# Causal masking and row maxima of the attention scores moved from TensorE plus a segmented reduce to fused VectorE add-and-max instructions

A Trainium2 kernel in raw Bass, reviewed for correctness before it was run.

## The reference

~~~python
import numpy as np
import jax
import jax.numpy as jnp
def _softmax(x, axis=-1):
    return jax.nn.softmax(x, axis=axis)
def _gelu(x):
    return jax.nn.gelu(x, approximate=True)
def _silu(x):
    return jax.nn.silu(x)
def _sigmoid(x):
    return jax.nn.sigmoid(x)
def _layernorm(x, axis=-1, eps=1e-05):
    m = jnp.mean(x, axis=axis, keepdims=True)
    v = jnp.var(x, axis=axis, keepdims=True)
    return (x - m) / jnp.sqrt(v + eps)
def _scatter_add(tgt, idx, src, axis=0):
    return tgt.at[idx].add(src)
def _segment_sum(src, seg, n):
    return jax.ops.segment_sum(src, seg, n)
kernel_name = 'mk_hybrid_d1_jaxref_r8_db9910'
def setup_inputs(seed: int=0):
    np.random.seed(seed)
    _w = jnp.asarray
    def _L0_attn_a_setup():
        import jax, jax.numpy as jnp
        import numpy as np
        D_MODEL = 256
        NUM_HEADS = 16
        DK = D_MODEL // NUM_HEADS
        key = jax.random.key(seed)
        kx, kq, kk, kv, ko = jax.random.split(key, 5)
        s = 1.0 / np.sqrt(D_MODEL)
        return {'x': jax.random.normal(kx, (4, 256, D_MODEL), dtype=jnp.float32), 'Wq': jax.random.normal(kq, (D_MODEL, D_MODEL), dtype=jnp.float32) * s, 'Wk': jax.random.normal(kk, (D_MODEL, D_MODEL), dtype=jnp.float32) * s, 'Wv': jax.random.normal(kv, (D_MODEL, D_MODEL), dtype=jnp.float32) * s, 'Wo': jax.random.normal(ko, (D_MODEL, D_MODEL), dtype=jnp.float32) * s}
    _L0_attn_a_in = _L0_attn_a_setup()
    def _L0_attn_b_setup():
        import jax, jax.numpy as jnp
        import numpy as np
        B, L, H, NH = (2, 256, 256, 16)
        K = H // NH
        EPS = 1e-05
        SCALE = K ** (-0.5)
        def _gla(q, k, v, g):
            def step(S, xs):
                q_t, k_t, v_t, g_t = xs
                S = jnp.exp(g_t)[:, :, None] * S + k_t[:, :, None] * v_t[:, None, :]
                o_t = jnp.einsum('bk,bkv->bv', q_t, S)
                return (S, o_t)
            S0 = jnp.zeros((q.shape[0], q.shape[2], v.shape[2]), dtype=q.dtype)
            xs = (jnp.swapaxes(q, 0, 1), jnp.swapaxes(k, 0, 1), jnp.swapaxes(v, 0, 1), jnp.swapaxes(g, 0, 1))
            _, o = jax.lax.scan(step, S0, xs)
            return jnp.swapaxes(o, 0, 1)
        key = jax.random.key(seed)
        k0, k1, k2, k3, k4 = jax.random.split(key, 5)
        std = 0.02
        return {'hidden_states': jax.random.normal(k0, (B, L, H), dtype=jnp.float32), 'Wq': jax.random.normal(k1, (K, H), dtype=jnp.float32) * std, 'Wk': jax.random.normal(k2, (K, H), dtype=jnp.float32) * std, 'Wog': jax.random.normal(k3, (H, H), dtype=jnp.float32) * std, 'Wig': jax.random.normal(k4, (H, H), dtype=jnp.float32) * std, 'g_weight': jnp.ones((H,), dtype=jnp.float32)}
    _L0_attn_b_in = _L0_attn_b_setup()
    def _L0_ffn_setup():
        import jax, jax.numpy as jnp
        import numpy as np
        HIDDEN = 256
        INTER = 1024
        COMPRESSION = 128.9
        def _n_ctrl(out_size, in_size):
            return max(16, int(out_size * in_size / COMPRESSION))
        def _catmull_rom_grid(n_ctrl, n_samples):
            t = np.linspace(0.0, n_ctrl - 1.0, n_samples, dtype=np.float64)
            i = np.clip(np.floor(t).astype(np.int64), 0, n_ctrl - 2)
            f = (t - i).astype(np.float32)
            idx = np.stack([np.clip(i + k, 0, n_ctrl - 1) for k in (-1, 0, 1, 2)], axis=0)
            return (jnp.asarray(idx.astype(np.int32)), jnp.asarray(f))
        def spline_reconstruct(control_points, out_size, in_size):
            n = out_size * in_size
            idx, f = _catmull_rom_grid(control_points.shape[0], n)
            p0, p1, p2, p3 = (control_points[idx[0]], control_points[idx[1]], control_points[idx[2]], control_points[idx[3]])
            f2 = f * f
            f3 = f2 * f
            w = 0.5 * (2.0 * p1 + (p2 - p0) * f + (2.0 * p0 - 5.0 * p1 + 4.0 * p2 - p3) * f2 + (3.0 * p1 - p0 - 3.0 * p2 + p3) * f3)
            return w.reshape(out_size, in_size)
        key = jax.random.key(seed)
        k0, k1, k2, k3 = jax.random.split(key, 4)
        hidden_states = jax.random.normal(k0, (4, 256, HIDDEN), dtype=jnp.float32)
        gate_cp = jax.random.normal(k1, (_n_ctrl(INTER, HIDDEN),), dtype=jnp.float32) * 0.02
        up_cp = jax.random.normal(k2, (_n_ctrl(INTER, HIDDEN),), dtype=jnp.float32) * 0.02
        down_cp = jax.random.normal(k3, (_n_ctrl(HIDDEN, INTER),), dtype=jnp.float32) * 0.02
        return {'hidden_states': hidden_states, 'gate_cp': gate_cp, 'up_cp': up_cp, 'down_cp': down_cp}
    _L0_ffn_in = _L0_ffn_setup()
    _d = {'L0_attn_a_x': _L0_attn_a_in['x'], 'L0_attn_a_Wq': _L0_attn_a_in['Wq'], 'L0_attn_a_Wk': _L0_attn_a_in['Wk'], 'L0_attn_a_Wv': _L0_attn_a_in['Wv'], 'L0_attn_a_Wo': _L0_attn_a_in['Wo'], 'L0_attn_b_Wq': _L0_attn_b_in['Wq'], 'L0_attn_b_Wk': _L0_attn_b_in['Wk'], 'L0_attn_b_Wog': _L0_attn_b_in['Wog'], 'L0_attn_b_Wig': _L0_attn_b_in['Wig'], 'L0_attn_b_g_weight': _L0_attn_b_in['g_weight'], 'L0_ffn_gate_cp': _L0_ffn_in['gate_cp'], 'L0_ffn_up_cp': _L0_ffn_in['up_cp'], 'L0_ffn_down_cp': _L0_ffn_in['down_cp']}
    _x0 = _d['L0_attn_a_x']
    _d['L0_attn_a_x'] = jax.random.normal(jax.random.fold_in(jax.random.key(seed), 1), (16, 256, 256), dtype=_x0.dtype)
    del _x0
    return _d
def reference(L0_attn_a_x, L0_attn_a_Wq, L0_attn_a_Wk, L0_attn_a_Wv, L0_attn_a_Wo, L0_attn_b_Wq, L0_attn_b_Wk, L0_attn_b_Wog, L0_attn_b_Wig, L0_attn_b_g_weight, L0_ffn_gate_cp, L0_ffn_up_cp, L0_ffn_down_cp):
    def _L0_attn_a_ref(x, Wq, Wk, Wv, Wo):
        import jax, jax.numpy as jnp
        import numpy as np
        D_MODEL = 256
        NUM_HEADS = 16
        DK = D_MODEL // NUM_HEADS
        B, S, D = x.shape
        H, dk = (NUM_HEADS, DK)
        q = (x @ Wq.T).reshape(B, S, H, dk).transpose(0, 2, 1, 3)
        k = (x @ Wk.T).reshape(B, S, H, dk).transpose(0, 2, 1, 3)
        v = (x @ Wv.T).reshape(B, S, H, dk).transpose(0, 2, 1, 3)
        scores = jnp.einsum('bhqd,bhkd->bhqk', q, k) / jnp.sqrt(jnp.float32(dk))
        causal = jnp.tril(jnp.ones((S, S), dtype=bool))
        scores = jnp.where(causal, scores, jnp.finfo(scores.dtype).min)
        probs = jax.nn.softmax(scores, axis=-1)
        attn = jnp.einsum('bhqk,bhkd->bhqd', probs, v)
        attn = attn.transpose(0, 2, 1, 3).reshape(B, S, D)
        return attn @ Wo.T
    def _L0_attn_b_ref(hidden_states, Wq, Wk, Wog, Wig, g_weight):
        import jax, jax.numpy as jnp
        import numpy as np
        B, L, H, NH = (2, 256, 256, 16)
        K = H // NH
        EPS = 1e-05
        SCALE = K ** (-0.5)
        def _gla(q, k, v, g):
            def step(S, xs):
                q_t, k_t, v_t, g_t = xs
                S = jnp.exp(g_t)[:, :, None] * S + k_t[:, :, None] * v_t[:, None, :]
                o_t = jnp.einsum('bk,bkv->bv', q_t, S)
                return (S, o_t)
            S0 = jnp.zeros((q.shape[0], q.shape[2], v.shape[2]), dtype=q.dtype)
            xs = (jnp.swapaxes(q, 0, 1), jnp.swapaxes(k, 0, 1), jnp.swapaxes(v, 0, 1), jnp.swapaxes(g, 0, 1))
            _, o = jax.lax.scan(step, S0, xs)
            return jnp.swapaxes(o, 0, 1)
        x = hidden_states
        q = x @ Wq.T
        k_sig = jax.nn.sigmoid(x @ Wk.T)
        q = jax.nn.silu(q) * SCALE
        gf = jax.nn.log_sigmoid(-k_sig)
        o = _gla(q, k_sig, x, gf)
        go = o @ Wog.T + x @ Wig.T
        rms = o * jax.lax.rsqrt(jnp.mean(o * o, axis=-1, keepdims=True) + EPS) * g_weight
        return rms * go * jax.nn.sigmoid(go)
    def _L0_ffn_ref(hidden_states, gate_cp, up_cp, down_cp):
        import jax, jax.numpy as jnp
        import numpy as np
        HIDDEN = 256
        INTER = 1024
        COMPRESSION = 128.9
        def _n_ctrl(out_size, in_size):
            return max(16, int(out_size * in_size / COMPRESSION))
        def _catmull_rom_grid(n_ctrl, n_samples):
            t = np.linspace(0.0, n_ctrl - 1.0, n_samples, dtype=np.float64)
            i = np.clip(np.floor(t).astype(np.int64), 0, n_ctrl - 2)
            f = (t - i).astype(np.float32)
            idx = np.stack([np.clip(i + k, 0, n_ctrl - 1) for k in (-1, 0, 1, 2)], axis=0)
            return (jnp.asarray(idx.astype(np.int32)), jnp.asarray(f))
        def spline_reconstruct(control_points, out_size, in_size):
            n = out_size * in_size
            idx, f = _catmull_rom_grid(control_points.shape[0], n)
            p0, p1, p2, p3 = (control_points[idx[0]], control_points[idx[1]], control_points[idx[2]], control_points[idx[3]])
            f2 = f * f
            f3 = f2 * f
            w = 0.5 * (2.0 * p1 + (p2 - p0) * f + (2.0 * p0 - 5.0 * p1 + 4.0 * p2 - p3) * f2 + (3.0 * p1 - p0 - 3.0 * p2 + p3) * f3)
            return w.reshape(out_size, in_size)
        gate_w = spline_reconstruct(gate_cp, INTER, HIDDEN)
        up_w = spline_reconstruct(up_cp, INTER, HIDDEN)
        down_w = spline_reconstruct(down_cp, HIDDEN, INTER)
        gate = jnp.einsum('bsh,ih->bsi', hidden_states, gate_w)
        up = jnp.einsum('bsh,ih->bsi', hidden_states, up_w)
        inter = jax.nn.silu(gate) * up
        return jnp.einsum('bsi,hi->bsh', inter, down_w)
    x = L0_attn_a_x
    x = x + _L0_attn_a_ref(_layernorm(x, axis=-1), L0_attn_a_Wq, L0_attn_a_Wk, L0_attn_a_Wv, L0_attn_a_Wo)
    x = x + _L0_ffn_ref(_layernorm(x, axis=-1), L0_ffn_gate_cp, L0_ffn_up_cp, L0_ffn_down_cp)
    x = x + _L0_attn_b_ref(_layernorm(x, axis=-1), L0_attn_b_Wq, L0_attn_b_Wk, L0_attn_b_Wog, L0_attn_b_Wig, L0_attn_b_g_weight)
    x = x + _L0_ffn_ref(_layernorm(x, axis=-1), L0_ffn_gate_cp, L0_ffn_up_cp, L0_ffn_down_cp)
    return x
_drawn_inputs = setup_inputs
def setup_inputs(seed=0):
    import zlib
    import numpy as np
    out = dict(_drawn_inputs(seed))
    spreads = {'L0_attn_b_g_weight': (1.0, 0.2)}
    factors = {'L0_attn_b_Wog': 2.934}
    for name, (base, spread) in spreads.items():
        noise = np.random.default_rng([zlib.crc32(name.encode()), seed]).standard_normal(out[name].shape)
        drawn = base * np.exp(spread * noise) if base else spread * noise
        out[name] = jnp.asarray(drawn.astype(out[name].dtype))
    for name, factor in factors.items():
        out[name] = (out[name] * factor).astype(out[name].dtype)
    return out
~~~

## The kernel before

This version passed the check below.

Parts that the change does not touch are left out, as marked.

~~~python
from contextlib import ExitStack
import numpy as np
import concourse.bass as bass
from concourse import mybir
ACT = mybir.ActivationFunctionType
ALU = mybir.AluOpType
AX = mybir.AxisListType
F32 = mybir.dt.float32
F32R = mybir.dt.float32r
BF16 = mybir.dt.bfloat16
P = 128
B = 16
S = 256
D = 256
NT = B * S // P
TB = S // P
CT = D // P
H = 16
DK = D // H
HH = 8
NP = H // 2
EPS = 1e-5
NEG = -3.0e38
INTER = 1024
MT = INTER // P
N_CTRL = 2033
WIN = 6
FRONT = 2
BACK = 3
N_CP = FRONT + N_CTRL + BACK
NF = 42
NFX = 3 * NF
NB = 14
XW = 388
KG = 16
NG = 7
GR = NG * KG
GROW = 2.0 ** 60
BIG = 3.0e38
LEAD = 2
LAG = 4
WDN = D + 4
HALF = 64
K_S = 3 * DK
K_ST = K_S + 2
PR = HH // 2
# ... lines 47 to 118 left out
def build(nc, x, a_wq, a_wk, a_wv, a_wo, b_wq, b_wk, b_wog, b_wig, g_weight, cpw_in, psi_in, feat_in, mom_in,
          windows, out):
    outer = ExitStack()
    with outer:
        def sb(name, shape, dt, where=outer):
            return where.enter_context(nc.sbuf_tensor(name, shape, dt))
        sems = {}
        def sem(name):
            sems[name] = outer.enter_context(nc.semaphore(name))
            return sems[name]
        bank = [outer.enter_context(nc.psum_tensor(f"bank{n}", [P, 512], F32)) for n in range(4)]
        pair_a = outer.enter_context(nc.psum_tensor("pair_a", [P, 2, 512], F32))
        pair_b = outer.enter_context(nc.psum_tensor("pair_b", [P, 2, 512], F32))
        bank_t, bank_p, bank_o, bank_y = bank
        prep_bank = bank + [pair_a[:, 0], pair_a[:, 1], pair_b[:, 0], pair_b[:, 1]]
        fill_bank = prep_bank[2:] + prep_bank[0:2]
        X = sb("X", [P, NT, D], F32)
        ident = sb("ident", [P, P], F32)
        ident16 = sb("ident16", [P, P], BF16)
        causal_neg = sb("causal_neg", [P, 2, P], BF16)
        half_neg = sb("half_neg", [P, 2, TB], F32)
        wog = sb("wog_hi", [P, CT, D], F32R), sb("wog_lo", [P, CT, D], F32R)
        wig = sb("wig_hi", [P, CT, D], F32R), sb("wig_lo", [P, CT, D], F32R)
        wqk_hi = sb("wqk_hi", [P, 2, CT, GR], F32R)
        wqk_lo = sb("wqk_lo", [P, 2, CT, GR], F32R)
        st = sb("st", [P, 2, TB, 6], F32)
        mv = sb("mv", [P, 2, TB, 2], F32)
        ve = sb("ve", [P, 2, TB], F32)
        rs = sb("rs", [P, 2, TB], F32)
        negm = sb("negm", [P, 2, TB], F32)
        nmr = sb("nmr", [P, 2, TB], F32)
        quarter = sb("quarter", [P, 1], F32)
        cst = sb("cst", [NFX, 2, MT, P], F32R)
        wd_hi = sb("wd_hi", [P, MT, D], F32R)
        wd_lo = sb("wd_lo", [P, MT, D], F32R)
# ... lines 154 to 161 left out
        psi = flat[:, 14 * D:14 * D + MT * NF * WIN].rearrange("p (m f w) -> p m f w", m=MT, f=NF)
        wdn = flat[:, 14 * D:14 * D + 8 * WDN].rearrange("p (q h d) -> p q h d", q=4, h=CT)
        with ExitStack() as at:
            wq, wk, wv = ((sb(n + "_hi", [P, CT, D], F32R, at), sb(n + "_lo", [P, CT, D], F32R, at))
                          for n in ("wq", "wk", "wv"))
            xn = sb("xn", [P, TB, D], F32, at)
            xT_hi = sb("xT_hi", [P, 2, CT, S], F32R, at)
            xT_lo = sb("xT_lo", [P, 2, CT, S], F32R, at)
            stage = sb("stage", [P, 2, 4, S], F32R, at)
            wo = sb("wo_hi", [P, CT, D], F32R, at), sb("wo_lo", [P, CT, D], F32R, at)
            cpw = sb("cpw", [P, 3, MT, WIN], F32, at)
            cx = sb("cx", [P, 2, MT, 3, NF], F32R, at)
            cd = sb("cd", [P, MT, NF], F32, at)
            stack = sb("stack", [P, 2, 2, PR, 2, S], F32R, at)
            V = sb("V", [P, 2, TB, H, 32], F32, at)
            mx = sb("mx", [P, 2, 2, PR, 3], F32, at)
            mx2 = sb("mx2", [P, 2, TB, HH], F32, at)
            mrow = sb("mrow", [HH, 2, 2, S], F32R, at)
            prob = sb("prob", [P, 4, 2, 3 * P], F32, at)
            oT = sb("oT", [P, 2, 2, S], F32, at)
            rden = sb("rden", [P, 2, TB, HH], F32, at)
            att = sb("att", [P, TB, D], F32, at)
            attT_hi = sb("attT_hi", [P, CT, S], F32R, at)
            attT_lo = sb("attT_lo", [P, CT, S], F32R, at)
        with ExitStack() as ft:
            xr = sb("xr", [P, 2 * TB, XW], F32, ft)
            xf = sb("xf", [P, CT, 2 * S], F32, ft)
            stk = sb("stk", [NFX, 2, 2 * S], F32R, ft)
            xe = sb("xe", [P, 2, 2 * TB, MT, 3, NF], F32R, ft)
            gact = sb("gact", [P, 2, 2 * S], F32, ft)
            inter = sb("inter", [P, 2, 2 * S], F32, ft)
# ... lines 193 to 219 left out
        wdx = nc.dram_tensor("wdx", [INTER + 1, D], F32, kind="Internal").ap()
# ... lines 221 to 227 left out
        s_ident = sem("ident_made")
        s_const = sem("constants_made")
        s_stack = sem("stack_rows_set")
        s_prep_ps, s_prep_hi, s_prep_lo = sem("prep_turned"), sem("prep_high"), sem("prep_low")
        s_gc, s_gload = sem("gla_constants_made"), sem("gla_constants_loaded")
        per = {}
        def counted(name, n):
            s = sem(name)
            per[s.name] = n
            return s
        a_bn, a_mv, a_ve = counted("a_bn", 2), counted("a_mv", 2), counted("a_ve", 1)
        a_xn = counted("a_xn", 2)
        a_xl = counted("a_xl", 1)
        a_qkl = counted("a_qkl", 2)
        a_mx = counted("a_mx", NP)
        a_m = counted("a_m", 4)
        a_mh, a_ml = counted("a_mh", 2), counted("a_ml", 2)
        a_rd, a_at = counted("a_rd", 2), counted("a_at", 2)
        a_atl = counted("a_atl", 1)
        a_res = counted("a_res", 1)
        by_dve = [a_bn, a_mv, a_ve, a_xn, a_xl, a_qkl, a_mx, a_m, a_mh, a_ml, a_rd, a_at, a_atl, a_res]
        a_rs, a_pm = counted("a_rs", 1), counted("a_pm", NP)
        by_pool = [a_rs, a_pm]
        a_xh, a_qkh = counted("a_xh", 1), counted("a_qkh", 2)
        a_v, a_e = counted("a_v", 1), counted("a_e", NP)
        a_o, a_ath = counted("a_o", 2), counted("a_ath", 1)
        by_act = [a_xh, a_qkh, a_v, a_e, a_o, a_ath]
        a_xT, a_qkp, a_vp = counted("a_xT", 1), counted("a_qkp", 2), counted("a_vp", 1)
        a_sp, a_mT, a_stp = counted("a_sp", NP), counted("a_mT", 2), counted("a_stp", NP)
        a_pv, a_ot, a_atT, a_y = counted("a_pv", NP), counted("a_ot", 2), counted("a_atT", 1), counted("a_y", 1)
        by_pe = [a_xT, a_qkp, a_vp, a_sp, a_mT, a_stp, a_pv, a_ot, a_atT, a_y]
        N_STACK = 6
        a_stk = [counted(f"a_stk{h}", 16 * N_STACK) for h in range(2)]
        a_md = [counted(f"a_md{h}", 64) for h in range(2)]
        passed_dve, passed_pool = sem("passed_dve"), sem("passed_pool")
        passed_act, passed_sp = sem("passed_act"), sem("passed_sp")
# ... lines 264 to 303 left out
        def upto(s, b, k):
            return per[s.name] * (b + LEAD) + k
        def mm3(pe, dst, l_hi, l_lo, r_hi, r_lo, first, last):
            pe.matmul(dst, l_hi, r_hi, start=first, stop=False)
            pe.matmul(dst, l_hi, r_lo, start=False, stop=False)
# ... lines 309 to 322 left out
        PAIRS = B // 2
# ... lines 324 to 353 left out
        def _(sp):
# ... lines 355 to 365 left out
            def stack_half(b, u, h, after_use=True):
                sp.wait_ge(a_qkh, upto(a_qkh, b, h + 1))
                sp.sem_inc(passed_sp, 1)
                sp.wait_ge(a_qkl, upto(a_qkl, b, h + 1))
                sp.sem_inc(passed_sp, 1)
                if after_use:
                    sp.wait_ge(a_stp, upto(a_stp, b - 2, 4 * h + 4))
                for a in range(2):
                    src = slice(HALF * a, HALF * a + HALF)
                    for r in range(3):
                        rows = slice(HALF * a + DK * r, HALF * a + DK * r + DK)
                        slots = slice(2 * r, 2 * r + 2) if r < 2 else slice(0, 4, 3)
                        sp.dma_start(stack[rows, u, h].bitcast(F32),
                                     stage[src, h, slots, :].bitcast(F32)).then_inc(a_stk[h], 16)
            def max_rows(b, u, h):
                sp.wait_ge(a_ml, upto(a_ml, b, h + 1))
                for a in range(2):
                    for n in range(2):
                        row = HALF * a + K_S + n
                        sp.dma_start(stack[row:row + 1, u, h, :, 0, :].bitcast(F32),
                                     mrow[PR * a:PR * a + PR, h, n, :].bitcast(F32)).then_inc(a_md[h], 16)
            for b in range(2):
                for h in range(2):
# ... lines 389 to 420 left out
            run_periods(sp, period)
            sp.wait_ge(a_res, upto(a_res, B - 1, 1))
            sp.dma_start(gw_row[:, :], g_weight.rearrange("(o c) -> o c", o=1).to_broadcast([P, D])
                         ).then_inc(s_gload, 16)
            sp.dma_start(win[:, :, :], windows).then_inc(s_gload, 16)
            with sp.Fori(0, PAIRS) as g:
                sp.wait_ge(f_.res, upto(f_.res, g + PAIRS, 2))
                sp.dma_start(out_t[:, bass.ds(2 * TB * g, 2 * TB), :],
                             X[:, bass.ds(2 * TB * g, 2 * TB), :]).then_inc(s_out, 16)
            sp.wait_ge(s_out, 16 * PAIRS)
        @block.gpsimd
        def _(pool):
            pool.memset(ident[:, :], 0.0).then_inc(s_ident, 1)
            pool.wait_ge(s_ident, 1)
            pool.affine_select(out=ident[:, :], in_=ident[:, :], compare_op=ALU.not_equal, fill=1.0, base=0,
                               pattern=[[-1, P]], channel_multiplier=1).then_inc(s_ident, 1)
            lead(pool, by_pool + f_.pool + g_.pool)
            pool.memset(causal_neg[:, :, :], 0.0).then_inc(s_const, 1)
            pool.memset(half_neg[:, :, :], -0.5).then_inc(s_const, 1)
            pool.memset(quarter[:, :], 0.25).then_inc(s_const, 1)
            pool.memset(V[:, :, :, :, DK:DK + 1], 1.0).then_inc(s_const, 1)
            pool.memset(V[:, :, :, :, DK + 1:32], 0.0).then_inc(s_const, 1)
            pool.wait_ge(s_const, 5)
            pool.affine_select(out=causal_neg[:, :, :], in_=causal_neg[:, :, :], compare_op=ALU.is_ge,
                               fill=NEG, base=0, pattern=[[0, 2], [-1, P]],
                               channel_multiplier=1).then_inc(s_const, 1)
            pool.wait_ge(s_ident, 2)
            pool.tensor_copy(ident16[:, :], ident[:, :]).then_inc(s_const, 1)
            def rstd(b, u):
                pool.wait_ge(a_ve, upto(a_ve, b, 1))
                pool.tensor_tensor(rs[:, u, :], ve[:, u, :], half_neg[:, 0, :], ALU.pow).then_inc(a_rs, 1)
            def mask(b, p):
                pool.wait_ge(a_e, upto(a_e, b, p + 1))
                pool.sem_inc(passed_pool, 1)
                diag = prob[:, p % 4, :, 0:2 * P].rearrange("p h (t q) -> p h t q", t=2)
                pool.affine_select(out=diag, in_=diag, compare_op=ALU.is_ge, fill=0.0, base=0,
                                   pattern=[[0, 2], [0, 2], [1, P]], channel_multiplier=-1).then_inc(a_pm, 1)
            def factors(w):
                done = 4 * w
                pool.wait_ge(s_cp, 32)
                pool.wait_ge(s_prep_ps, 7)
                if w:
                    pool.wait_ge(s_c, done)
                pool.tensor_tensor(prod, psi, cpw[:, w].rearrange("p m (o k) -> p m o k", o=1)
                                   .to_broadcast([P, MT, NF, WIN]), ALU.mult).then_inc(s_c, 1)
                pool.wait_ge(s_c, done + 1)
                pool.tensor_tensor(prod[:, :, :, 0:3], prod[:, :, :, 0:3], prod[:, :, :, 3:6], ALU.add).then_inc(s_c, 1)
                pool.wait_ge(s_c, done + 2)
                pool.tensor_tensor(prod[:, :, :, 0], prod[:, :, :, 0], prod[:, :, :, 1], ALU.add).then_inc(s_c, 1)
                pool.wait_ge(s_c, done + 3)
                dst = cx[:, w, :, 0].bitcast(F32) if w < 2 else cd[:, :, :]
                pool.tensor_tensor(dst, prod[:, :, :, 0], prod[:, :, :, 2], ALU.add).then_inc(s_c, 1)
            def low_factors(w):
                pool.wait_ge(s_ch, w + 1)
# ... lines 475 to 477 left out
            rstd(1, 1)
            pool.wait_ge(a_xn, upto(a_xn, 1, 2))
            for w in range(3):
                factors(w)
# ... lines 482 to 553 left out
            def g_residual(n):
# ... lines 555 to 562 left out
                tok = X[:, bass.ds(TB * n, TB), :]
                pool.tensor_tensor(tok, tok, rms, ALU.add).then_inc(g_.res, 1)
            def gla():
                g_rstd(0, 0)
# ... lines 567 to 592 left out
            run_periods(pool, period)
            pool.wait_ge(a_res, upto(a_res, B - 1, 1))
            pool.memset(causal01[:, :, :], 1.0).then_inc(s_gc, 1)
            pool.wait_ge(s_gc, 2)
            pool.affine_select(out=causal01[:, 0, 0:P], in_=causal01[:, 0, 0:P], compare_op=ALU.is_ge, fill=0.0,
                               base=0, pattern=[[1, P]], channel_multiplier=-1).then_inc(s_gc, 1)
            pool.affine_select(out=causal01[:, 1, :], in_=causal01[:, 1, :], compare_op=ALU.is_ge, fill=0.0,
                               base=-P, pattern=[[1, S]], channel_multiplier=-1).then_inc(s_gc, 1)
            pool.memset(dk[:, S - 1:S], 0.0).then_inc(s_gc, 1)
            run_f1()
# ... lines 603 to 605 left out
        def _(pe):
            lead(pe, by_pe + f_.pe + g_.pe)
            pe.wait_ge(s_ident, 2)
            pe.wait_ge(s_w, 16 * 8)
            for n in range(6):
# ... lines 611 to 621 left out
            def turn_x(b, u):
                pe.wait_ge(a_xn, upto(a_xn, b, 2))
                for c in range(CT):
                    for t in range(TB):
# ... lines 626 to 635 left out
                for t in range(TB):
                    for c in range(CT):
                        tok = slice(P * t, P * t + P)
                        i = mm3(pe, bank_y[:, D * t:D * t + D], xT_hi[:, u, c, tok], xT_lo[:, u, c, tok],
                                wv[0][:, c, :], wv[1][:, c, :], c == 0, c == CT - 1)
                i.then_inc(a_vp, 1)
            def scores(b, u, p, both=False):
                h = p // 4
                if p % 4 == 0:
                    pe.wait_ge(a_stk[h], upto(a_stk[h], b, 16 * N_STACK))
                pe.wait_ge(a_mx, upto(a_mx, b, p - both))
                dst = pair_a if both and p % 2 else pair_b
                for t, at_col in ((1, 0), (0, S)):
                    for n in range(2):
                        rows = slice(HALF * n, HALF * n + K_S)
                        pe.matmul(dst[:, n, at_col:at_col + S], stack[rows, u, h, p % PR, 0, P * t:P * t + P],
                                  stack[rows, u, h, p % PR, 1, :], start=(t == 1), stop=False,
                                  tile_position=(HALF * n, 0))
                return dst
            def hide_future(dst):
                for n in range(2):
                    i = pe.matmul(dst[:, n, P:3 * P], ident16[:, :],
                                  causal_neg[:, :, :].rearrange("p a b -> p (a b)"), start=False, stop=True)
                i.then_inc(a_sp, 1)
            def turn_max(b, h):
                pe.wait_ge(a_m, upto(a_m, b, 2 * h + 2))
                for t in range(TB):
                    i = pe.transpose(bank_t[0:HH, P * t:P * t + P], mx2[:, h, t, :], ident[:, :])
                i.then_inc(a_mT, 1)
            def shifted(b, u, p):
                h = p // 4
                if p % 4 == 0:
                    pe.wait_ge(a_md[h], upto(a_md[h], b, 64))
                pe.wait_ge(a_e, upto(a_e, b, p))
                for t, at_col in ((1, 0), (0, S)):
                    for n in range(2):
                        rows = slice(HALF * n, HALF * n + K_ST)
                        i = pe.matmul(pair_a[:, n, at_col:at_col + S], stack[rows, u, h, p % PR, 1, P * t:P * t + P],
                                      stack[rows, u, h, p % PR, 0, :], start=True, stop=True,
                                      tile_position=(HALF * n, 0))
                i.then_inc(a_stp, 1)
# ... lines 677 to 699 left out
            def turn_att(b):
                pe.wait_ge(a_at, upto(a_at, b, 2))
                for c in range(CT):
                    for t in range(TB):
                        i = pe.transpose(bank_t[:, S * c + P * t:S * c + P * t + P], att[:, t, P * c:P * c + P], ident[:, :])
                i.then_inc(a_atT, 1)
            def proj_out(b):
                pe.wait_ge(a_atl, upto(a_atl, b, 1))
                for t in range(TB):
                    for c in range(CT):
# ... lines 710 to 724 left out
            def turn_down(half):
                if half == 0:
                    pe.wait_ge(a_qkl, upto(a_qkl, 2, 2))
                else:
                    pe.wait_ge(s_ce, 5)
# ... lines 730 to 732 left out
            def down_rows(n):
# ... lines 734 to 737 left out
                if n == 1:
                    pe.wait_ge(a_at, upto(a_at, 0, 1))
                if n > 1:
                    pe.wait_ge(s_wdn, n - 1)
                for k in range(4):
                    i = pe.matmul((bank_p, bank_y)[c][:, P * k:P * k + P], feat[:, 4 * half + k, P * c:P * c + P],
                                  cdT[:, 4 * half + k, :], start=True, stop=True)
                i.then_inc(s_ct, 1)
            for b in range(2):
                if b:
                    pe.wait_ge(a_xl, upto(a_xl, b - 1, 1))
                turn_x(b, b)
                pe.wait_ge(a_xl, upto(a_xl, b, 1))
                if b:
                    pe.wait_ge(a_qkl, upto(a_qkl, b - 1, 2))
                proj_qk(b, b, 0)
                pe.wait_ge(a_qkl, upto(a_qkl, b, 1))
                if b == 0:
                    proj_qk(b, b, 1)
                else:
                    pe.wait_ge(s_prep_lo, 7)
                    pe.wait_ge(s_const, 7)
                    for p in range(4):
                        hide_future(scores(0, 0, p, both=True))
                    turn_max(0, 0)
                    proj_qk(b, b, 1)
                    for p in range(4, NP):
                        hide_future(scores(0, 0, p, both=True))
                if b == 0:
                    pe.wait_ge(s_prep_lo, 4)
                    proj_v(0, 0)
            pe.wait_ge(a_mx, upto(a_mx, 0, NP))
            def period(b, j, u, prev=True, nxt=True, nxt2=True, nxt3=True):
                for p in range(NP):
                    shifted(b, u, p)
                    if nxt:
                        hide_future(scores(b + 1, 1 - u, p))
                    if p % 2 == 0 and (p or prev):
                        weigh(b if p else b - 1, u if p else 1 - u, (p - 2) % NP)
                    if isinstance(b, int) and b == 0:
                        if p < 4:
                            turn_factors(p)
                        if p == 4:
                            pe.wait_ge(s_ce, 4)
                        if p > 5:
                            turn_down(p - 6)
                    if isinstance(b, int) and b == 1:
                        if p < 2:
                            down_rows(2 * p)
                            down_rows(2 * p + 1)
                        if p == 2:
                            pe.wait_ge(s_wdn, 4)
                    if p == 0 and nxt2:
                        pe.wait_ge(a_ml, upto(a_ml, b, 1))
                        turn_x(b + 2, u)
                    if p == 1:
                        if nxt2:
                            pe.wait_ge(a_xl, upto(a_xl, b + 2, 1))
                        else:
                            pe.wait_ge(a_ml, upto(a_ml, b, 1))
                        turn_max(b, 1)
                    if p == 2 and prev:
                        pe.wait_ge(a_at, upto(a_at, b - 1, 1))
                        turn_o(b - 1, 1)
                    if p == 3:
                        if prev:
                            pe.wait_ge(a_ml, upto(a_ml, b, 2))
                            turn_att(b - 1)
                        if nxt2:
                            pe.wait_ge(a_xl, upto(a_xl, b + 2, 1))
                            pe.wait_ge(a_res, upto(a_res, b - 2, 1))
                            pe.wait_ge(a_qkl, upto(a_qkl, b + 1, 2))
                            proj_qk(b + 2, u, 0)
                    if p == 4 and nxt:
                        pe.wait_ge(a_at, upto(a_at, b - 1, 2))
                        if not prev:
                            pe.wait_ge(a_v, upto(a_v, 0, 1))
                        proj_v(b + 1, 1 - u)
                    if p == 5:
                        if nxt2:
                            pe.wait_ge(a_qkl, upto(a_qkl, b + 2, 1))
                            proj_qk(b + 2, u, 1)
                        if nxt:
                            pe.wait_ge(a_ml, upto(a_ml, b, 2))
                            pe.wait_ge(a_atl, upto(a_atl, b - 1, 1))
                            turn_max(b + 1, 0)
                    if p == 6:
                        if nxt:
                            pe.wait_ge(a_v, upto(a_v, b + 1, 1))
                        else:
                            pe.wait_ge(a_at, upto(a_at, b - 1, 2))
                        turn_o(b, 0)
                    if p == 7 and prev:
                        if nxt2:
                            pe.wait_ge(a_qkl, upto(a_qkl, b + 2, 2))
                        pe.wait_ge(a_res, upto(a_res, b - 2, 1))
                        proj_out(b - 1)
                    if not nxt:
                        if p == 0:
                            pe.wait_ge(a_mx, upto(a_mx, B - 1, NP))
                        if p in (1, 2):
                            f1_turn(0, 0, p - 1, pair_b[:, p - 1, :])
# ... lines 840 to 842 left out
            def ffn(base, tail):
                def turn_in(g, u, c, dst):
                    pe.wait_ge(f_.xn, upto(f_.xn, base + g, 4))
                    for t in range(2 * TB):
                        i = pe.transpose(dst[:, P * t:P * t + P], xr[:, t, P * c:P * c + P],
                                         ident[:, :])
                    i.then_inc(f_.xT, 1)
                def moments(g, dst):
                    pe.wait_ge(s_mom, 16)
                    pe.wait_ge(f_.xa, upto(f_.xa, base + g, 1))
# ... lines 853 to 907 left out
                return turn_in, moments, turn_rows, run
            def g_turn(n, u, dst=bank_t):
                pe.wait_ge(g_.xn, upto(g_.xn, n, 2))
                pe.wait_ge(g_.xl, upto(g_.xl, n - 1, 1))
# ... lines 912 to 1014 left out
        def _(act):
# ... lines 1016 to 1244 left out
            def g_normalise(n, u):
                act.wait_ge(g_.rr, upto(g_.rr, n, 1))
                act.wait_ge(g_.res, upto(g_.res, n - 1, 1))
                for q in range(TB):
                    act.activation(rms[:, q, :], out_bank(u, q)[:, 0:D], ACT.Copy,
                                   scale=rr[:, q:q + 1]).then_inc(g_.rm, 1)
            def gla():
                g_high_values(0, 0)
# ... lines 1253 to 1302 left out
        def _(dve):
            for u in range(2):
                for a in range(2):
                    rows = slice(HALF * a + 2 * DK, HALF * a + HALF)
                    dve.memset(stack[rows, u, :, :, 1].bitcast(F32), 1.0).then_inc(s_stack, 1)
            lead(dve, by_dve + f_.dve + g_.dve)
            def stats(b, u):
                for t in range(TB):
                    dve.bn_stats(st[:, u, t, :], X[:, bass.ds(TB * b + t, 1), :]).then_inc(a_bn, 1)
                dve.wait_ge(a_bn, upto(a_bn, b, TB))
                dve.sem_inc(passed_dve, 1)
                for t in range(TB):
                    dve.bn_aggr(mv[:, u, t, :], st[:, u, t, :]).then_inc(a_mv, 1)
                dve.wait_ge(a_mv, upto(a_mv, b, 2))
                dve.tensor_scalar(ve[:, u, :], mv[:, u, :, 1], EPS, None, ALU.add).then_inc(a_ve, 1)
            def normalise(b, u):
                dve.wait_ge(a_rs, upto(a_rs, b, 1))
                dve.wait_ge(a_xT, upto(a_xT, b - 1, 1))
                for t in range(TB):
                    dve.tensor_scalar(xn[:, t, :], X[:, bass.ds(TB * b + t, 1), :], mv[:, u, t, 0:1],
                                      rs[:, u, t:t + 1], ALU.subtract, ALU.mult).then_inc(a_xn, 1)
            def low_weights(n):
                hi, lo = (wq, wk, wv, wo, wog, wig)[n]
# ... lines 1326 to 1335 left out
                                          ALU.subtract)
                i.then_inc(s_prep_lo, 1)
            def low_xT(b, u, used=True):
                dve.wait_ge(a_xh, upto(a_xh, b, 1))
                if used:
                    dve.wait_ge(a_vp, upto(a_vp, b - 2, 1))
                dve.tensor_tensor(xT_lo[:, u], bank_t[:, :].rearrange("p (c t) -> p c t", c=CT),
                                  xT_hi[:, u].bitcast(F32), ALU.subtract).then_inc(a_xl, 1)
            def low_qk(b, h):
                dve.wait_ge(a_qkh, upto(a_qkh, b, h + 1))
                dve.tensor_tensor(stage[:, h, 2:0:-1, :], bank_p[:, :].rearrange("p (n t) -> p n t", n=2),
                                  stage[:, h, 0:4:3, :].bitcast(F32), ALU.subtract).then_inc(a_qkl, 1)
            def maxima(b, p, both=False):
                dve.wait_ge(a_sp, upto(a_sp, b, p + 1))
                if p % 4 == 0:
                    dve.wait_ge(a_m, upto(a_m, b - 1, 2 * (p // 4) + 2))
                h = p // 4
                src = pair_a if both and p % 2 else pair_b
                dve.tensor_reduce(mx[:, h, :, p % PR, :], src[:, :, 0:3 * P].rearrange("p n (t k) -> p n t k", t=3),
                                  AX.X, ALU.max).then_inc(a_mx, 1)
            def merge_max(b, h):
                dve.wait_ge(a_mx, upto(a_mx, b, 4 * h + 4))
                dve.wait_ge(a_mT, upto(a_mT, b - 1, h + 1))
                both = mx[:, h].rearrange("p a i k -> p (a i) k")
                dve.tensor_copy(mx2[:, h, 0, :], both[:, :, 2]).then_inc(a_m, 1)
                dve.tensor_tensor(mx2[:, h, 1, :], both[:, :, 0], both[:, :, 1], ALU.max).then_inc(a_m, 1)
            def split_max(b, h):
                dve.wait_ge(a_mT, upto(a_mT, b, h + 1))
                dve.wait_ge(a_md[h], upto(a_md[h], b - 1, 64))
                dve.tensor_scalar(mrow[:, h, 0, :], bank_t[0:HH, 0:S], -1.0, None, ALU.mult).then_inc(a_mh, 1)
                dve.wait_ge(a_mh, upto(a_mh, b, h + 1))
                dve.scalar_tensor_tensor(out=mrow[:, h, 1, :], in0=bank_t[0:HH, 0:S], scalar=-1.0,
                                         in1=mrow[:, h, 0, :].bitcast(F32), op0=ALU.mult,
                                         op1=ALU.subtract).then_inc(a_ml, 1)
            def divide(b, h):
                dve.wait_ge(a_ot, upto(a_ot, b, h + 1))
                dve.wait_ge(a_at, upto(a_at, b - 1, h + 1))
                dve.reciprocal(rden[:, h], bank_y4[:, :, :, DK]).then_inc(a_rd, 1)
                dve.wait_ge(a_rd, upto(a_rd, b, h + 1))
                dve.wait_ge(a_atT, upto(a_atT, b - 1, 1))
                dst = att[:, :, P * h:P * h + P].rearrange("p t (h w) -> p t h w", w=DK)
                dve.tensor_tensor(dst, bank_y4[:, :, :, 0:DK],
                                  rden[:, h].rearrange("p t (h o) -> p t h o", o=1).to_broadcast([P, TB, HH, DK]),
                                  ALU.mult).then_inc(a_at, 1)
            def low_att(b):
                dve.wait_ge(a_ath, upto(a_ath, b, 1))
                dve.wait_ge(a_y, upto(a_y, b - 1, 1))
                dve.tensor_tensor(attT_lo[:, :, :], bank_t[:, :].rearrange("p (c t) -> p c t", c=CT),
                                  attT_hi[:, :, :].bitcast(F32), ALU.subtract).then_inc(a_atl, 1)
            def residual(b):
                dve.wait_ge(a_y, upto(a_y, b, 1))
                tok = X[:, bass.ds(TB * b, TB), :]
                dve.tensor_tensor(tok, bank_p[:, :].rearrange("p (t c) -> p t c", t=TB), tok,
                                  ALU.add).then_inc(a_res, 1)
            dve.wait_ge(s_x[0], 16)
            stats(0, 0)
            for n in range(3):
                low_weights(n)
            normalise(0, 0)
            low_weights(3)
            dve.wait_ge(s_x[1], 16)
            stats(1, 1)
            low_xT(0, 0, False)
            low_weights(4)
            low_weights(5)
            low_gla_weights()
            normalise(1, 1)
            low_qk(0, 0)
            low_qk(0, 1)
            low_xT(1, 1, False)
            low_qk(1, 0)
            for p in range(4):
                maxima(0, p, both=True)
            merge_max(0, 0)
            split_max(0, 0)
            low_qk(1, 1)
            for p in range(4, NP):
                maxima(0, p, both=True)
            merge_max(0, 1)
            dve.wait_ge(s_x[2], 16)
            stats(2, 0)
            normalise(2, 0)
            def period(b, j, u, prev=True, nxt=True, nxt2=True, nxt3=True):
                for p in range(NP):
                    if nxt:
                        maxima(b + 1, p)
                        if p == 3:
                            merge_max(b + 1, 0)
                        if p == 7:
                            merge_max(b + 1, 1)
                    if p == 0 and nxt2:
                        low_xT(b + 2, u)
                    if p == 1:
                        split_max(b, 1)
                    if p == 2 and prev:
                        divide(b - 1, 1)
                    if p == 3:
                        if prev:
                            low_att(b - 1)
                    if p == 4 and nxt3:
                        if not isinstance(b, int) or b > 0:
                            dve.wait_ge(s_x[3], 16 * b)
                        stats(b + 3, 1 - u)
                    if p == 6:
                        divide(b, 0)
# ... lines 1441 to 1448 left out
                    if nxt and not nxt2:
                        if p == 4:
                            dve.wait_ge(a_res, upto(a_res, 1, 1))
                            f1_stats(0)
                        if p == 6:
# ... lines 1454 to 1467 left out
            def ffn(base, tail):
                def stats4(g):
# ... lines 1470 to 1476 left out
                    dve.wait_ge(f_.mv, upto(f_.mv, base + g, 4))
                    dve.tensor_scalar(ve[:, :, :], mv[:, :, :, 1], EPS, None, ALU.add).then_inc(f_.ve, 1)
                def normalise4(g, u):
                    dve.wait_ge(f_.rs, upto(f_.rs, base + g, 1))
                    dve.wait_ge(f_.ml, upto(f_.ml, base + g - 1, 1))
                    for t in range(2 * TB):
                        dve.tensor_scalar(xr[:, t, 0:D], X[:, bass.ds(2 * TB * g + t, 1), :],
                                          mv[:, t // TB, t % TB, 0:1], rs[:, t // TB, t % TB:t % TB + 1],
                                          ALU.subtract, ALU.mult).then_inc(f_.xn, 1)
                def store_turned(g, src):
                    dve.wait_ge(f_.xT, upto(f_.xT, base + g, 2))
                    dve.wait_ge(f_.mp, upto(f_.mp, base + g - 1, 1))
                    dve.tensor_copy(xf[:, 1, :], src[:, :]).then_inc(f_.xc, 1)
                def gated(g, m):
                    dve.wait_ge(f_.upp, upto(f_.upp, base + g, m + 1))
# ... lines 1492 to 1499 left out
                def residual2(g, h):
                    dve.wait_ge(f_.dp, upto(f_.dp, base + g, MT + h))
                    tok = X[:, bass.ds(2 * TB * g + TB * h, TB), :]
                    dve.tensor_tensor(tok, (bank_o, bank_y)[h][:, :].rearrange("p (t c) -> p t c", t=TB), tok,
                                      ALU.add).then_inc(f_.res, 1)
                def period(g, u, prev=True, nxt=True, nxt2=True):
                    for m in range(MT):
# ... lines 1507 to 1526 left out
            def g_stats(n, u):
# ... lines 1528 to 1534 left out
                dve.tensor_scalar(negm[:, u, :], mv[:, u, :, 0], -1.0, None, ALU.mult).then_inc(g_.nm, 1)
                dve.tensor_scalar(ve[:, u, :], mv[:, u, :, 1], EPS, None, ALU.add).then_inc(g_.ve, 1)
            def g_low_turned(n, u, src=bank_t):
                dve.wait_ge(g_.xh, upto(g_.xh, n, 1))
                dve.wait_ge(g_.gi, upto(g_.gi, n - 2, 1))
                dve.tensor_tensor(gT_lo[:, u], src[:, :].rearrange("p (c t) -> p c t", c=CT),
                                  gT_hi[:, u].bitcast(F32), ALU.subtract).then_inc(g_.xl, 1)
            def g_scans(n):
                dve.wait_ge(g_.w, upto(g_.w, n, 4))
                dve.wait_ge(g_.qd, upto(g_.qd, n - 1, 1))
                dve.tensor_tensor_scan(fq, dq, win[:, 1], 0.0, ALU.mult, ALU.add).then_inc(g_.sf, 1)
                dve.tensor_tensor_scan(fk[64:GR, ::-1], dk[64:GR, ::-1], win[64:GR, 3, ::-1], 0.0, ALU.mult,
                                       ALU.add).then_inc(g_.sb, 1)
            def g_decayed(n):
                dve.wait_ge(g_.sf, upto(g_.sf, n, 1))
# ... lines 1550 to 1630 left out
def kernel(**inputs):
# ... lines 1632 to 1650 left out
    args = [nc.dram_tensor(n, a.shape, mybir.dt.from_np(a.dtype), kind="ExternalInput").ap()
            for n, a in arrays.items()]
    result = nc.dram_tensor("result", (B, S, D), F32, kind="ExternalOutput").ap()
# ... lines 1654 to 1656 left out
~~~

## The change

The row maximum of the causal scores used to need two extra bf16 matmuls per head pair to add the mask, a three-segment `tensor_reduce` into `mx`, and a merge step into `mx2`. This version leaves the raw scores in PSUM. One `tensor_tensor_reduce` per head and query tile adds an fp32 `causal_neg` and takes the maximum straight into a column of `mx2`. It removes `ident16`, `mx`, `hide_future`, `merge_max` and the semaphore `a_m`, which takes work off TensorE and shortens the chain to `turn_max`.

~~~diff
--- before.py
+++ after.py
@@ -133,10 +133,9 @@
         prep_bank = bank + [pair_a[:, 0], pair_a[:, 1], pair_b[:, 0], pair_b[:, 1]]
         fill_bank = prep_bank[2:] + prep_bank[0:2]
         X = sb("X", [P, NT, D], F32)
         ident = sb("ident", [P, P], F32)
-        ident16 = sb("ident16", [P, P], BF16)
-        causal_neg = sb("causal_neg", [P, 2, P], BF16)
+        causal_neg = sb("causal_neg", [P, S], F32)
         half_neg = sb("half_neg", [P, 2, TB], F32)
         wog = sb("wog_hi", [P, CT, D], F32R), sb("wog_lo", [P, CT, D], F32R)
         wig = sb("wig_hi", [P, CT, D], F32R), sb("wig_lo", [P, CT, D], F32R)
         wqk_hi = sb("wqk_hi", [P, 2, CT, GR], F32R)
@@ -173,9 +172,9 @@
             cx = sb("cx", [P, 2, MT, 3, NF], F32R, at)
             cd = sb("cd", [P, MT, NF], F32, at)
             stack = sb("stack", [P, 2, 2, PR, 2, S], F32R, at)
             V = sb("V", [P, 2, TB, H, 32], F32, at)
-            mx = sb("mx", [P, 2, 2, PR, 3], F32, at)
+            shown = sb("shown", [P, S], F32, at)
             mx2 = sb("mx2", [P, 2, TB, HH], F32, at)
             mrow = sb("mrow", [HH, 2, 2, S], F32R, at)
             prob = sb("prob", [P, 4, 2, 3 * P], F32, at)
             oT = sb("oT", [P, 2, 2, S], F32, at)
@@ -239,14 +238,13 @@
         a_xn = counted("a_xn", 2)
         a_xl = counted("a_xl", 1)
         a_qkl = counted("a_qkl", 2)
         a_mx = counted("a_mx", NP)
-        a_m = counted("a_m", 4)
         a_mh, a_ml = counted("a_mh", 2), counted("a_ml", 2)
         a_rd, a_at = counted("a_rd", 2), counted("a_at", 2)
         a_atl = counted("a_atl", 1)
         a_res = counted("a_res", 1)
-        by_dve = [a_bn, a_mv, a_ve, a_xn, a_xl, a_qkl, a_mx, a_m, a_mh, a_ml, a_rd, a_at, a_atl, a_res]
+        by_dve = [a_bn, a_mv, a_ve, a_xn, a_xl, a_qkl, a_mx, a_mh, a_ml, a_rd, a_at, a_atl, a_res]
         a_rs, a_pm = counted("a_rs", 1), counted("a_pm", NP)
         by_pool = [a_rs, a_pm]
         a_xh, a_qkh = counted("a_xh", 1), counted("a_qkh", 2)
         a_v, a_e = counted("a_v", 1), counted("a_e", NP)
@@ -434,19 +432,16 @@
             pool.wait_ge(s_ident, 1)
             pool.affine_select(out=ident[:, :], in_=ident[:, :], compare_op=ALU.not_equal, fill=1.0, base=0,
                                pattern=[[-1, P]], channel_multiplier=1).then_inc(s_ident, 1)
             lead(pool, by_pool + f_.pool + g_.pool)
-            pool.memset(causal_neg[:, :, :], 0.0).then_inc(s_const, 1)
+            pool.memset(causal_neg[:, :], 0.0).then_inc(s_const, 1)
             pool.memset(half_neg[:, :, :], -0.5).then_inc(s_const, 1)
             pool.memset(quarter[:, :], 0.25).then_inc(s_const, 1)
             pool.memset(V[:, :, :, :, DK:DK + 1], 1.0).then_inc(s_const, 1)
             pool.memset(V[:, :, :, :, DK + 1:32], 0.0).then_inc(s_const, 1)
             pool.wait_ge(s_const, 5)
-            pool.affine_select(out=causal_neg[:, :, :], in_=causal_neg[:, :, :], compare_op=ALU.is_ge,
-                               fill=NEG, base=0, pattern=[[0, 2], [-1, P]],
-                               channel_multiplier=1).then_inc(s_const, 1)
-            pool.wait_ge(s_ident, 2)
-            pool.tensor_copy(ident16[:, :], ident[:, :]).then_inc(s_const, 1)
+            pool.affine_select(out=causal_neg[:, P:S], in_=causal_neg[:, P:S], compare_op=ALU.is_ge,
+                               fill=NEG, base=0, pattern=[[-1, P]], channel_multiplier=1).then_inc(s_const, 1)
             def rstd(b, u):
                 pool.wait_ge(a_ve, upto(a_ve, b, 1))
                 pool.tensor_tensor(rs[:, u, :], ve[:, u, :], half_neg[:, 0, :], ALU.pow).then_inc(a_rs, 1)
             def mask(b, p):
@@ -647,19 +642,14 @@
                 dst = pair_a if both and p % 2 else pair_b
                 for t, at_col in ((1, 0), (0, S)):
                     for n in range(2):
                         rows = slice(HALF * n, HALF * n + K_S)
-                        pe.matmul(dst[:, n, at_col:at_col + S], stack[rows, u, h, p % PR, 0, P * t:P * t + P],
-                                  stack[rows, u, h, p % PR, 1, :], start=(t == 1), stop=False,
+                        i = pe.matmul(dst[:, n, at_col:at_col + S], stack[rows, u, h, p % PR, 0, P * t:P * t + P],
+                                  stack[rows, u, h, p % PR, 1, :], start=True, stop=True,
                                   tile_position=(HALF * n, 0))
-                return dst
-            def hide_future(dst):
-                for n in range(2):
-                    i = pe.matmul(dst[:, n, P:3 * P], ident16[:, :],
-                                  causal_neg[:, :, :].rearrange("p a b -> p (a b)"), start=False, stop=True)
                 i.then_inc(a_sp, 1)
             def turn_max(b, h):
-                pe.wait_ge(a_m, upto(a_m, b, 2 * h + 2))
+                pe.wait_ge(a_mx, upto(a_mx, b, 4 * h + 4))
                 for t in range(TB):
                     i = pe.transpose(bank_t[0:HH, P * t:P * t + P], mx2[:, h, t, :], ident[:, :])
                 i.then_inc(a_mT, 1)
             def shifted(b, u, p):
@@ -755,24 +745,23 @@
                 if b == 0:
                     proj_qk(b, b, 1)
                 else:
                     pe.wait_ge(s_prep_lo, 7)
-                    pe.wait_ge(s_const, 7)
                     for p in range(4):
-                        hide_future(scores(0, 0, p, both=True))
+                        scores(0, 0, p, both=True)
                     turn_max(0, 0)
                     proj_qk(b, b, 1)
                     for p in range(4, NP):
-                        hide_future(scores(0, 0, p, both=True))
+                        scores(0, 0, p, both=True)
                 if b == 0:
                     pe.wait_ge(s_prep_lo, 4)
                     proj_v(0, 0)
             pe.wait_ge(a_mx, upto(a_mx, 0, NP))
             def period(b, j, u, prev=True, nxt=True, nxt2=True, nxt3=True):
                 for p in range(NP):
                     shifted(b, u, p)
                     if nxt:
-                        hide_future(scores(b + 1, 1 - u, p))
+                        scores(b + 1, 1 - u, p)
                     if p % 2 == 0 and (p or prev):
                         weigh(b if p else b - 1, u if p else 1 - u, (p - 2) % NP)
                     if isinstance(b, int) and b == 0:
                         if p < 4:
@@ -1347,19 +1336,21 @@
                                   stage[:, h, 0:4:3, :].bitcast(F32), ALU.subtract).then_inc(a_qkl, 1)
             def maxima(b, p, both=False):
                 dve.wait_ge(a_sp, upto(a_sp, b, p + 1))
                 if p % 4 == 0:
-                    dve.wait_ge(a_m, upto(a_m, b - 1, 2 * (p // 4) + 2))
+                    dve.wait_ge(a_mT, upto(a_mT, b - 1, p // 4 + 1))
+                dve.sem_inc(passed_dve, 1)
                 h = p // 4
                 src = pair_a if both and p % 2 else pair_b
-                dve.tensor_reduce(mx[:, h, :, p % PR, :], src[:, :, 0:3 * P].rearrange("p n (t k) -> p n t k", t=3),
-                                  AX.X, ALU.max).then_inc(a_mx, 1)
-            def merge_max(b, h):
-                dve.wait_ge(a_mx, upto(a_mx, b, 4 * h + 4))
-                dve.wait_ge(a_mT, upto(a_mT, b - 1, h + 1))
-                both = mx[:, h].rearrange("p a i k -> p (a i) k")
-                dve.tensor_copy(mx2[:, h, 0, :], both[:, :, 2]).then_inc(a_m, 1)
-                dve.tensor_tensor(mx2[:, h, 1, :], both[:, :, 0], both[:, :, 1], ALU.max).then_inc(a_m, 1)
+                for t in range(TB):
+                    keys = slice(P - P * t, S)
+                    cols = slice(S, S + P) if t == 0 else slice(0, S)
+                    for n in range(2):
+                        at = PR * n + p % PR
+                        i = dve.tensor_tensor_reduce(out=shown[:, keys], in0=src[:, n, cols], in1=causal_neg[:, keys],
+                                                     scale=1.0, scalar=NEG, op0=ALU.add, op1=ALU.max,
+                                                     accum_out=mx2[:, h, t, at:at + 1])
+                i.then_inc(a_mx, 1)
             def split_max(b, h):
                 dve.wait_ge(a_mT, upto(a_mT, b, h + 1))
                 dve.wait_ge(a_md[h], upto(a_md[h], b - 1, 64))
                 dve.tensor_scalar(mrow[:, h, 0, :], bank_t[0:HH, 0:S], -1.0, None, ALU.mult).then_inc(a_mh, 1)
@@ -1403,27 +1394,22 @@
             low_qk(0, 0)
             low_qk(0, 1)
             low_xT(1, 1, False)
             low_qk(1, 0)
+            dve.wait_ge(s_const, 6)
             for p in range(4):
                 maxima(0, p, both=True)
-            merge_max(0, 0)
             split_max(0, 0)
             low_qk(1, 1)
             for p in range(4, NP):
                 maxima(0, p, both=True)
-            merge_max(0, 1)
             dve.wait_ge(s_x[2], 16)
             stats(2, 0)
             normalise(2, 0)
             def period(b, j, u, prev=True, nxt=True, nxt2=True, nxt3=True):
                 for p in range(NP):
                     if nxt:
                         maxima(b + 1, p)
-                        if p == 3:
-                            merge_max(b + 1, 0)
-                        if p == 7:
-                            merge_max(b + 1, 1)
                     if p == 0 and nxt2:
                         low_xT(b + 2, u)
                     if p == 1:
                         split_max(b, 1)
~~~

## The check

The check is the build for the chip, then a run in the instruction-level simulator with its race detector on. The run must end, and the outputs must be finite and agree with the reference within bounds. The ways it can end:

A. it passes
B. a data race: two accesses to the same memory (SBUF, PSUM or DRAM) that nothing orders, a PSUM bank conflict among them
C. a semaphore race: a wait that different increments can meet, or an increment or clear that is not ordered with a wait and can change what the wait sees
D. deadlock or hang: instructions wait on each other for ever, whether the build finds the cycle, the simulator stops, or the run times out
E. NaN or inf turns up in an output or on the way
F. wrong values: finite, but they differ from the reference by more than the check allows
G. a read of memory that was never written or still holds another tile's data, or an access out of bounds
H. the build refuses the kernel: no space, an operand or instruction that the hardware rules do not allow, or a check of the builder such as low-precision accumulation
I. the chip stops the program with an error

## The review, before the run

**Layout and mask.** `scores` puts query tile 1 in columns 0:256 of each bank and tile 0 in 256:512.
- For t=0, `keys` is 128:256 and `cols` is 256:384. That pairs keys 0..127 with the triangle in `causal_neg[:, P:S]`.
- For t=1, both slices are 0:256: zeros over the first 128 keys, then the triangle.
- The select keeps p - j >= 0, which is causal.
- `at = PR * n + p % PR` equals the old `(a i)` flattening, so the head order in `mx2` is unchanged.

**Numerics.** -3.0e38 plus a modest score stays finite in fp32. The diagonal is always visible, so every maximum is a real score.

**PSUM bits.** Both matmuls of a bank now have `start=True`. The Trainium skill's PSUM page says this clears flags and leaves data in place, and nothing accumulates afterwards. `shifted` already uses the same pattern.

**`pair_b` / `pair_a`.** PE writes and DVE reads.
- `a_sp` sits on the last of four matmuls, and `a_mx` on the last of four reduces.
- `scores` waits on `upto(a_mx, b, p - both)`. At p=3 in the prologue that is 16+2=18, so maxima 0 and 1 are done and `pair_a` is free.
- `a_mx` still counts 8 per batch.
- The kernel already relies on a last-instruction increment on DVE: an `i.then_inc(s_prep_lo, 1)` follows what looks like a loop.

**`mx2`.** DVE now writes it directly.
- Write after PE read: `a_mT` at `upto(a_mT, b - 1, p // 4 + 1)`, waited on at p%4==0. For batch 0 the values are 3 and 4, and the lead value is 4.
- In period b, `maxima(b+1, 4)` needs `turn_max(b, 1)`, which PE issues at p=1. `split_max(b, 1)` has already waited for it, so there is no cycle.
- PE reads after `upto(a_mx, b, 4 * h + 4)`, which is 20 for the first half of batch 0. DVE reaches that after four `maxima`, before `split_max(0, 0)` needs the transpose.

**Constants.** `s_const` now ends at 6: five memsets and one select.
- DVE waits for 6 before the first `maxima`.
- PE loses its own wait for 7, which also covered the memsets of `V`. It still gets that order through DVE's wait for 6, then `a_mx`, then PE's wait on `a_mx`, before any `weigh`.
- A leftover wait for 7 in the unseen lines would hang. The one visible wait for 7, PE's, was removed.

**Space and aliasing.** The outer scope grows by 256 bytes per partition, and the attention scope by 1024-192=832. In the attention scope, only tiles after `V` shift relative to the scope's base. The visible `ft` tiles total 54,848 bytes and end inside `stack`, so their overlay is unchanged. Capacity cannot be proved from the visible lines, but about 1 KiB is small.

**Operands.** Each reduce has one PSUM input and one SBUF input, all starting at partition 0. The [P,1] accumulator columns are distinct. `dve.sem_inc(passed_dve, 1)` puts a sequencer instruction between the waits and the reduce, as `stats` already does before `bn_aggr`.

**Least trust: `shown`.** All four reduces of each `maxima`, and every later `maxima`, write overlapping columns of this one tile with no wait between them. Nothing ever reads it.
- The only hazard is write after write on VectorE, a strict FIFO queue according to the Trainium skill's TensorE page. The hazard measured in the skill's VectorE page is read after write on one engine, which does not occur here.
- Against that, the kernel does wait on its own engine before overwriting something it has read: `a_at` before `rden`, `s_c` before `prod`, and the old `a_m` before `mx`. A detector that demands a semaphore for every same-engine overlap would report this tile at the second reduce.
- The `a_at` wait looks redundant, since PE already waits on `a_at` before producing `a_ot`. Those waits may therefore be caution rather than a requirement.
- Unread output written in order by one engine is most likely accepted.

The second doubt is whether the build accepts `tensor_tensor_reduce` with add, max and an fp32 accumulator. Nothing visible has used it before.

Chances: A 0.52, B 0.29, C 0.02, D 0.03, E 0.01, F 0.03, G 0.01, H 0.08, I 0.01.

Forecast: A.

## The result

The version failed with a data race.

~~~text
RaceCondition: Single-core race (core 0)
WRITE(shown) without proper synchronization with prior op WRITE(shown) which is DVE instruction #37, but this WRITE is only synchronized with DVE instructions through #36.
Prior Instruction I-8840 : DVE TENSOR_TENSOR_REDUCE_ADD_MAX out=[dt.float32@shown_set+128:[[256, 128], [1, 128]], dt.float32@mx2_set:[[32, 128], [1, 1]]] in=[dt.float32@pair_b_set+256:[[1024, 128], [1, 128]], dt.float32@causal_neg_set+128:[[256, 128], [1, 128]], -300000000000000000000000000000000000000, 1] isa_opcode=174 verify=True op_name=TENSOR_TENSOR_REDUCE_ADD_MAX rd1_en=True subdim=0 shape=CustomDveShape.TTSS imm2=0.0 row=1 perf_max=0 stateful=False 
Current Instruction I-8841 : DVE TENSOR_TENSOR_REDUCE_ADD_MAX out=[dt.float32@shown_set+128:[[256, 128], [1, 128]], dt.float32@mx2_set+4:[[32, 128], [1, 1]]] in=[dt.float32@pair_b_set+768:[[1024, 128], [1, 128]], dt.float32@causal_neg_set+128:[[256, 128], [1, 128]], -300000000000000000000000000000000000000, 1] isa_opcode=174 verify=True op_name=TENSOR_TENSOR_REDUCE_ADD_MAX rd1_en=True subdim=0 shape=CustomDveShape.TTSS imm2=0.0 row=1 perf_max=0 stateful=False 
~~~

## The repair

A later version passed the same check. Against the failing version:

~~~diff
--- before.py
+++ after.py
@@ -167,19 +167,18 @@
             xT_hi = sb("xT_hi", [P, 2, CT, S], F32R, at)
             xT_lo = sb("xT_lo", [P, 2, CT, S], F32R, at)
             stage = sb("stage", [P, 2, 4, S], F32R, at)
             wo = sb("wo_hi", [P, CT, D], F32R, at), sb("wo_lo", [P, CT, D], F32R, at)
             cpw = sb("cpw", [P, 3, MT, WIN], F32, at)
             cx = sb("cx", [P, 2, MT, 3, NF], F32R, at)
             cd = sb("cd", [P, MT, NF], F32, at)
             stack = sb("stack", [P, 2, 2, PR, 2, S], F32R, at)
             V = sb("V", [P, 2, TB, H, 32], F32, at)
-            shown = sb("shown", [P, S], F32, at)
             mx2 = sb("mx2", [P, 2, TB, HH], F32, at)
             mrow = sb("mrow", [HH, 2, 2, S], F32R, at)
             prob = sb("prob", [P, 4, 2, 3 * P], F32, at)
             oT = sb("oT", [P, 2, 2, S], F32, at)
             rden = sb("rden", [P, 2, TB, HH], F32, at)
             att = sb("att", [P, TB, D], F32, at)
             attT_hi = sb("attT_hi", [P, CT, S], F32R, at)
             attT_lo = sb("attT_lo", [P, CT, S], F32R, at)
         with ExitStack() as ft:
@@ -1340,19 +1339,19 @@
                     dve.wait_ge(a_mT, upto(a_mT, b - 1, p // 4 + 1))
                 dve.sem_inc(passed_dve, 1)
                 h = p // 4
                 src = pair_a if both and p % 2 else pair_b
                 for t in range(TB):
                     keys = slice(P - P * t, S)
                     cols = slice(S, S + P) if t == 0 else slice(0, S)
                     for n in range(2):
                         at = PR * n + p % PR
-                        i = dve.tensor_tensor_reduce(out=shown[:, keys], in0=src[:, n, cols], in1=causal_neg[:, keys],
+                        i = dve.tensor_tensor_reduce(out=src[:, n, cols], in0=src[:, n, cols], in1=causal_neg[:, keys],
                                                      scale=1.0, scalar=NEG, op0=ALU.add, op1=ALU.max,
                                                      accum_out=mx2[:, h, t, at:at + 1])
                 i.then_inc(a_mx, 1)
             def split_max(b, h):
                 dve.wait_ge(a_mT, upto(a_mT, b, h + 1))
                 dve.wait_ge(a_md[h], upto(a_md[h], b - 1, 64))
                 dve.tensor_scalar(mrow[:, h, 0, :], bank_t[0:HH, 0:S], -1.0, None, ALU.mult).then_inc(a_mh, 1)
                 dve.wait_ge(a_mh, upto(a_mh, b, h + 1))
                 dve.scalar_tensor_tensor(out=mrow[:, h, 1, :], in0=bank_t[0:HH, 0:S], scalar=-1.0,
~~~

## Which parts matter

Each of these was run through the same check:

- only the part of the repair at lines 1349 to 1349 (from `i = dve.tensor_tensor_reduce(out=shown[:, keys], in0=src[:, n, cols], `) of the failing version: passed the check

## Why

**The fault.** Every reduce in `maxima` writes its elementwise result to one scratch tile:

`i = dve.tensor_tensor_reduce(out=shown[:, keys], in0=src[:, n, cols], in1=causal_neg[:, keys],`

`keys` depends on `t` only, so the `n = 0` and `n = 1` reduces of one `t` write the same columns. The only increment on a reduce, `i.then_inc(a_mx, 1)`, follows both loops. The waits and `dve.sem_inc(passed_dve, 1)` stand before them. Nothing makes the second reduce wait for the first.

**The message.** `mx2` holds 2·2·8 = 32 floats per partition, at offset 16h + 8t + at.
- The prior instruction writes `mx2_set` at offset 0 and reads `pair_b_set+256`. That is h=0, t=0, n=0, p=0, with `cols` 256:384.
- The current one writes `mx2_set+4` and reads `pair_b_set+768`. 512+256 gives n=1, and `at` = 4·1+0.
- Both write `shown_set+128`, 128 wide, which is `keys` 128:256.

These are the first two reduces of a `p = 0` call. They fit `maxima(0, 0, both=True)`, the earliest such call in DVE's program.

"through #36" also fits. Before `scores(0, 0, 0, both=True)`, PE waits on `upto(a_qkl, b, 1)` with b=1. `low_qk(1, 0)` supplies that increment, and it is the last DVE compute before the first reduce. DVE then waits on `a_sp`. So DVE's history up to `low_qk(1, 0)` comes back to it through PE, and the first reduce does not. The absolute number 36 cannot be counted, because parts of the DVE program are left out.

**The extent.** The t=1 reduces write columns 0:256 and overlap as well. Neighbouring calls within each half of the prologue are also unordered on `shown`: with `both=True`, `scores` waits only for `p - 1` maxima. Calls 3 and 4 are ordered, because PE runs `turn_max(0, 0)`, which waits for four maxima, before `scores` at p=4. In the periods it waits for `p`, so successive calls there are ordered through PE and the fault lies inside each call. The message names only the first pair; these further overlaps are read from the code.

**The repair.** `out=src[:, n, cols]` writes each result over the scores it was computed from.
- Within a call the four outputs are disjoint: two values of `n`, and columns 256:384 against 0:256.
- Between calls on one PSUM pair, DVE's `a_mx` gates PE's next `scores`, and `a_sp` gates DVE's next reduce. In the prologue `pair_b` comes back two calls later, and `p - both` covers that.
- In the code shown the raw scores have no other reader, since `shifted` computes its own into `pair_a`.

The overlap itself is gone, so this is a cure and not a silencing of the check. Line 1349 alone passed the check. Deleting the `shown` declaration frees 1024 bytes per partition and was not needed to pass.

**Not settled.** A same-engine wait between the reduces, or a separate scratch region for each write that can overlap, would probably also pass; not run. The cost of writing back to PSUM is not measured.

## On a chip

Probably only the checker objects: a passing version drops the `shown` tile altogether, so nothing reads it, and the order of two writes to it cannot change a result. This rests on the code and the repair; the Trainium skill's page on VectorE measures stale data for an unguarded read after write on one engine, and no such read of `shown` exists.

## The review in hindsight

The review named the cause and the spot, then forecast A. It wrote that a strict detector "would report this tile at the second reduce", which is what happened. The wrong step was "Unread output written in order by one engine is most likely accepted." It took queue order as synchronisation, and took the absence of a reader as a defence, against the kernel habits it had just listed.

It dismissed those habits by way of one redundant wait, `a_at` before `rden`. Another wait it listed is not redundant. In `factors`, `pool.wait_ge(s_c, done)` before `prod` is overwritten waits on Pool's own increments, and no other visible line orders that reuse. That passing code suggested that same-engine overlaps are given a semaphore, even though it is on Pool.

The review also overstated one point. Successive `maxima` in the periods are ordered through `a_mx` and `a_sp`. Only the reduces inside one call, and neighbouring calls within each half of the prologue, are not.

## What to carry to other kernels

When an instruction with an accumulator output replaces a plain reduction, check where its elementwise output goes. A throwaway tile shared by consecutive VectorE instructions with no wait or explicit drain between them is a write-after-write overlap, and this race detector reports it even on one engine and with no reader. Look for a destination that is disjoint per instruction and already ordered by existing semaphores; here, writing in place over the consumed PSUM input passed.
